# A change to a kernel

A Trainium2 kernel in raw Bass for eight cores. Each change is traced through the code before it is run; then its result is given, and at the end why.

## The inputs

From the reference program:

~~~python
kernel_name = 'mk_recurrent_d1_jaxref_2048_06e6ce'
~~~

The reference program's inputs, by name, type and shape, before any split over the cores:

~~~text
L0_attn_x: float32 [4, 4096, 2048]
L0_attn_Wq: float32 [2048, 2048]
L0_attn_Wk: float32 [2048, 2048]
L0_attn_Wv: float32 [2048, 2048]
L0_attn_Wo: float32 [2048, 2048]
L0_ffn_shared_w1: float32 [2, 2048, 1408]
L0_ffn_shared_b1: float32 [2, 1408]
L0_ffn_shared_w2: float32 [2, 1408, 2048]
L0_ffn_shared_b2: float32 [2, 2048]
L0_ffn_routed_w1: float32 [16, 2048, 1408]
L0_ffn_routed_b1: float32 [16, 1408]
L0_ffn_routed_w2: float32 [16, 1408, 2048]
L0_ffn_routed_b2: float32 [16, 2048]
L0_ffn_centroids: float32 [16, 2048]
L0_ffn_bias: float32 [16]
~~~

## The kernel

This version passes the check below. Parts that the changes do not touch are left out, as marked.

~~~python
import numpy as np
import ml_dtypes
from contextlib import ExitStack
import concourse.bass as bass
import concourse.mybir as mybir
from concourse.bass_utils import run_bass_kernel_spmd
F32 = mybir.dt.float32
BF16 = mybir.dt.bfloat16
I32 = mybir.dt.int32
AF = mybir.ActivationFunctionType
ALU = mybir.AluOpType
AX = mybir.AxisListType
D = 2048
# ... lines 14 to 17 left out
NT = 16
NTA = 20
H = 16
# ... lines 21 to 41 left out
    def sem(self, name):
        if name not in self.h:
            self.h[name] = self.ctx.enter_context(self.nc.semaphore(name))
            self.c[name] = 0
        return self.h[name]
    def inc(self, name, instr, k):
        instr.then_inc(self.sem(name), k)
        self.c[name] += k
# ... lines 50 to 53 left out
def build_program():
# ... lines 55 to 57 left out
    wqk = nc.dram_tensor("wqk", [2 * H * 128, DC * 128], F32, kind="ExternalInput").ap()
# ... lines 59 to 76 left out
    qt_d = nc.dram_tensor("qt_d", [NT * 128, H * 128], BF16, kind="Internal").ap()
    kt_d = nc.dram_tensor("kt_d", [NTA * 128, H * 128], BF16, kind="Internal").ap()
# ... lines 79 to 88 left out
    L = Ledger(nc, gctx)
# ... lines 90 to 92 left out
    stats = gctx.enter_context(nc.sbuf_tensor("stats", [128, NTA, 2], F32))
# ... lines 94 to 175 left out
    with ExitStack() as p1:
# ... lines 177 to 234 left out
        def _(v):
            prol(v)
            def normalise(tt):
                v.wait_ge(L.sem("p1_sd"), tt + 1)
                v.reciprocal(out=stats[:, tt, 1:2], in_=sdb[tt % 2][:])
                v.tensor_copy(out=stats[:, tt, 0:1], in_=mv[tt % 2][:, 0:1])
                v.drain()
# ... lines 242 to 246 left out
                i = v.tensor_scalar(out=xn32[tt % 3][:], in0=xb[tt % 3][:],
                                    scalar1=stats[:, tt, 0:1], scalar2=stats[:, tt, 1:2],
                                    op0=ALU.subtract, op1=ALU.mult)
                L.inc("p1_xn", i, 1)
            for tt in range(NTA):
# ... lines 252 to 254 left out
                v.drain()
# ... lines 256 to 261 left out
            v.drain()
# ... lines 263 to 296 left out
    with ExitStack() as p2:
# ... lines 298 to 304 left out
        units = [(hp, g, part) for part in range(2) for hp in range(H // 2)
                 for g in range(4 + part)]
        NPR = H
        pair_of = [part * (H // 2) + hp for hp, g, part in units]
        last_of = [max(u for u in range(len(units)) if pair_of[u] == k) for k in range(NPR)]
        @block.sync
        def _(sy):
# ... lines 312 to 316 left out
            for u, (hp, g, part) in enumerate(units):
                sy.wait_ge(L.sem("p2_rt"), u + 1)
                dst = kt_d if part else qt_d
                for x in range(2):
                    for k in range(2):
                        to = bass.AP(dst.tensor,
                                     (g * 512 + x * 64) * (H * 128) + (2 * hp + k) * 128,
                                     [[H * 128, 64], [128 * H * 128, 4], [1, 128]])
# ... lines 325 to 353 left out
        def _(v):
            prol(v)
            v.wait_ge(L.sem("p2_tb"), 32)
            for u, (hp, g, part) in enumerate(units):
# ... lines 358 to 360 left out
                for x, tt in ((0, tE), (1, tO)):
                    v.wait_ge(L.sem("p2_mm"), 2 * u + x + 1)
                    v.scalar_tensor_tensor(out=tt[0][:], in0=psq[u % 3][x][:], scalar=scale,
                                           in1=cs, op0=ALU.mult, op1=ALU.mult)
                    i = v.scalar_tensor_tensor(out=tt[1][:], in0=psq[u % 3][x][:], scalar=scale,
                                               in1=sn, op0=ALU.mult, op1=ALU.mult)
                L.inc("p2_ev", i, 1)
                v.drain()
# ... lines 369 to 372 left out
                i = v.tensor_tensor(out=rot[u % 3][1][:], in0=tE[1][:], in1=tO[0][:], op=ALU.add)
                L.inc("p2_rt", i, 1)
                v.drain()
        barrier(["p2_tb", "p2_mm", "p2_ev", "p2_rt", "p2_qw0", "p2_qw1", "p2_qw2"])
    with pv as pr:
# ... lines 378 to 420 left out
        def _(v):
            prol(v)
            v.tensor_tensor(out=sc[:], in0=sgr[:], in1=bc(bplane[:], [[0, NT], [1, 16]]),
                            op=ALU.add)
            v.drain()
            for r in range(KR):
                src = sc if r == 0 else cur[(r - 1) % 2]
                v.reduce_max(out=mr[:, r, :], in_=src[:], axis=AX.X)
                v.drain()
                v.tensor_tensor(out=eq[:], in0=src[:], in1=bc(mr[:, r, :], [[1, NT], [0, 16]]),
                                op=ALU.is_equal)
                v.drain()
                v.tensor_tensor(out=cand[:], in0=eq[:], in1=rev_b, op=ALU.mult)
                v.drain()
                v.reduce_max(out=mi[:], in_=cand[:], axis=AX.X)
                v.drain()
                v.tensor_tensor(out=oh[r][:], in0=cand[:], in1=bc(mi[:], [[1, NT], [0, 16]]),
                                op=ALU.is_equal)
                v.drain()
                if r < KR - 1:
                    v.scalar_tensor_tensor(out=cur[r % 2][:], in0=oh[r][:], scalar=-3e38,
                                           in1=src[:], op0=ALU.mult, op1=ALU.add)
                    v.drain()
            v.tensor_tensor(out=mk0[:], in0=oh[0][:], in1=oh[1][:], op=ALU.add)
            v.tensor_tensor(out=mk1[:], in0=oh[2][:], in1=oh[3][:], op=ALU.add)
            v.drain()
            i = v.tensor_tensor(out=mkb[:], in0=mk0[:], in1=mk1[:], op=ALU.add)
            L.inc("r_mk", i, 1)
            v.tensor_tensor(out=mkf[:], in0=mk0[:], in1=mk1[:], op=ALU.add)
            v.tensor_tensor(out=ms[0][:], in0=mr[:, 0, :], in1=mr[:, 1, :], op=ALU.add)
            v.drain()
            v.tensor_tensor(out=ms[1][:], in0=ms[0][:], in1=mr[:, 2, :], op=ALU.add)
            v.drain()
            v.tensor_tensor(out=ms[0][:], in0=ms[1][:], in1=mr[:, 3, :], op=ALU.add)
            v.drain()
            v.tensor_single_scalar(out=ms[1][:], in_=ms[0][:], scalar=1e-8, op=ALU.max)
            v.drain()
            v.reciprocal(out=rec[:], in_=ms[1][:])
            v.drain()
            v.tensor_tensor(out=gate[:], in0=mr[:], in1=bc(rec[:], [[0, KR], [1, NT]]),
                            op=ALU.mult)
            v.tensor_tensor(out=tmp3[:], in0=sc[:], in1=mkf[:], op=ALU.mult)
            v.drain()
            i = v.tensor_tensor(out=gm[:], in0=tmp3[:], in1=bc(rec[:], [[1, NT], [0, 16]]),
                                op=ALU.mult)
# ... lines 466 to 469 left out
            v.drain()
            for t_ in range(1, NT):
                v.tensor_tensor(out=off[:, t_, :], in0=off[:, t_ - 1, :],
                                in1=tot_s[:, t_ - 1, :], op=ALU.add)
                v.drain()
            v.tensor_tensor(out=nex[:], in0=off[:, NT - 1, :], in1=tot_s[:, NT - 1, :],
                            op=ALU.add)
            v.drain()
            v.tensor_tensor(out=bcmp[:], in0=bc(nex[:], [[1, 16], [0, NK]]), in1=kio_b,
                            op=ALU.is_gt)
            v.drain()
            v.reduce_sum(out=blk[:], in_=bcmp[:], axis=AX.X)
            v.drain()
            v.tensor_copy(out=cum[0][:], in_=blk[:])
            v.drain()
            for k in range(4):
                st = 1 << k
                a, b = cum[k % 2], cum[(k + 1) % 2]
                v.tensor_tensor(out=b[:, st:], in0=a[:, st:], in1=a[:, :16 - st], op=ALU.add)
                v.tensor_copy(out=b[:, :st], in_=a[:, :st])
                v.drain()
            v.tensor_tensor(out=base[:], in0=cum[0][:], in1=blk[:], op=ALU.subtract)
            v.tensor_tensor(out=slot[:], in0=pspre[:], in1=off[:], op=ALU.add)
            v.tensor_tensor(out=ecmp[:], in0=bc(cum[0][:], [[0, NBK], [1, 16]]), in1=bio_b,
                            op=ALU.is_le)
            v.drain()
            v.scalar_tensor_tensor(out=tmp3[:], in0=bc(base[:], [[0, NT], [1, 16]]),
                                   scalar=float(BT), in1=slot[:], op0=ALU.mult, op1=ALU.add)
            v.reduce_sum(out=eb[:], in_=ecmp[:], axis=AX.X)
            v.drain()
            for r in range(KR):
                v.tensor_tensor(out=oh[r][:], in0=oh[r][:], in1=tmp3[:], op=ALU.mult)
            v.drain()
            for r in range(KR):
                v.reduce_sum(out=slf[:, r, :], in_=oh[r][:], axis=AX.X)
            v.drain()
# ... lines 506 to 508 left out
            v.drain()
# ... lines 510 to 512 left out
            v.tensor_scalar(out=bidf[:], in0=widf[:], scalar1=128.0, scalar2=pcol,
                            op0=ALU.mult, op1=ALU.add)
            v.drain()
            v.memset(chg[:, NA:NA + 1], 1.0)
            v.drain()
            i = v.tensor_copy(out=bidx[:], in_=bidf[:])
            L.inc("r_bi", i, 1)
            v.scalar_tensor_tensor(out=eb[:], in0=chg[:], scalar=-SKIP, in1=bidf[:],
                                   op0=ALU.mult, op1=ALU.add)
            v.drain()
            v.tensor_single_scalar(out=widf[:], in_=eb[:], scalar=SKIP, op=ALU.add)
            v.drain()
            i = v.tensor_copy(out=widx[:], in_=widf[:])
            L.inc("r_wi", i, 1)
        def prefix_counts(t):
            t.wait_ge(L.sem("r_mk"), 1)
            i = t.matmul(pspre[:].rearrange("p t e -> p (t e)"), upb[:],
                         mkb[:].rearrange("p t e -> p (t e)"), start=True, stop=True)
            L.inc("r_pre", i, 1)
            i = t.matmul(pstot[:].rearrange("p t e -> p (t e)"), ones2[:],
                         mkb[:].rearrange("p t e -> p (t e)"), start=True, stop=True)
            L.inc("r_pre", i, 1)
        def gates_T(t, q4):
            if q4 == 0:
                t.wait_ge(L.sem("r_gm"), 1)
            for k in range(4):
                i = t.transpose(out=psgt[:, k * 128:(k + 1) * 128],
                                in_=gm[:, q4 * 4 + k, :], identity=iden32[:])
            L.inc("r_gt", i, 1)
        @block.tensor
        def _(t):
            prol(t)
            for gv in range(4 * NTA):
                do, tt = divmod(gv, NTA)
                if tt == 0:
                    t.wait_ge(L.sem(f"v_wd{do % 2}"), 32 * (do // 2 + 1))
                if gv == 12:
                    prefix_counts(t)
                if gv in (16, 20, 24, 28):
                    if gv > 16:
                        t.wait_ge(L.sem("r_gte"), (gv - 16) // 4)
                    gates_T(t, (gv - 16) // 4)
                if gv >= 3:
                    t.wait_ge(L.sem("v_ev"), gv - 2)
                for dc in range(DC):
                    i = t.matmul(psv[gv % 3][:], xnT_sl(tt, dc), wvb[do % 2][:, dc, :],
                                 start=(dc == 0), stop=(dc == DC - 1))
                L.inc("v_mm", i, 1)
        @block.scalar
        def _(s):
            prol(s)
            for gv in range(4 * NTA):
                if gv in (17, 21, 25, 29):
                    q4 = (gv - 17) // 4
                    s.wait_ge(L.sem("r_gt"), q4 + 1)
                    i = s.copy(out=GTb[0:16, q4 * 512:(q4 + 1) * 512], in_=psgt[:])
                    L.inc("r_gte", i, 1)
                s.wait_ge(L.sem("v_mm"), gv + 1)
                if gv >= 4:
                    s.wait_ge(L.sem(f"v_st{gv % 4}"), 16 * (gv // 4))
                i = s.copy(out=vstg[gv % 4][:], in_=psv[gv % 3][:])
                L.inc("v_ev", i, 1)
        @block.gpsimd
        def _(g):
            prol(g)
            g.memset(zerf[:], 0.0)
            i = g.memset(zer[:], 0)
            L.inc("r_z", i, 1)
            g.wait_ge(L.sem("r_z"), 1)
            i = g.dma_start(out=inv_d.rearrange("(p c) o -> p (c o)", p=128), in_=zer[:])
            L.inc("r_zd", i, 16)
            i = g.dma_start(out=sg_d.rearrange("(p c) o -> p (c o)", p=128), in_=zerf[:])
            L.inc("r_zd", i, 16)
            g.wait_ge(L.sem("r_zd"), 32)
            g.wait_ge(L.sem("r_sl"), 1)
            for r in range(KR):
                for t_ in range(NT):
                    i = g.indirect_dma_start(
                        out=inv_d,
                        out_offset=bass.IndirectOffsetOnAxis(ap=slot_i[:, r, t_:t_ + 1], axis=0),
                        in_=tokid[:, t_:t_ + 1], in_offset=None)
                    L.inc("r_sct", i, 16)
            g.wait_ge(L.sem("v_mm"), NTA)
            load_wv(g, 2)
            g.wait_ge(L.sem("v_mm"), 2 * NTA)
            load_wv(g, 3)
# ... lines 599 to 611 stand in the diff
                L.inc(f"v_st{gv % 4}", i, 16)
            sy.wait_ge(L.sem("r_gte"), 4)
            i = sy.dma_start(out=gtb_d, in_=GTb[:])
            L.inc("r_gtd", i, 16)
            sy.wait_ge(L.sem("r_sct"), L.n("r_sct"))
            with nc.allow_non_contiguous_dma(reason="one token number per row"):
                i = sy.dma_start(out=inv_s[:],
                                 in_=inv_d.rearrange("(c p) o -> p (c o)", p=128))
            L.inc("r_inv", i, 16)
        barrier(["r_inv", "r_wi", "r_gtd", "v_st0", "v_st1",
                 "v_st2", "v_st3", "v_xt"])
    sC.close()
    sB.close()
    sA.close()
    sW = ExitStack()
    w1A = [sW.enter_context(nc.sbuf_tensor(f"w1A_{g}", [128, DC, 128 * (hi - lo)], BF16))
           for g, (lo, hi) in enumerate(W1G)]
    with ExitStack() as p4:
        def buf(name, shape, dt):
            return p4.enter_context(nc.sbuf_tensor(name, shape, dt))
        wo_s = buf("wo_s", [128, H, D], BF16)
        masks = buf("masks", [128, 25, 128], BF16)
        kts = [buf(f"kts{i}", [128, H * 128], BF16) for i in range(6)]
        vs = [buf(f"vs{i}", [128, D], BF16) for i in range(6)]
        qts = [buf(f"qts{i}", [128, H * 128], BF16) for i in range(2)]
        sst = [buf(f"sst{i}", [128, 512], BF16) for i in range(3)]
        aoT = [buf(f"aoT{i}", [128, H, 128], BF16) for i in range(2)]
        pa = [buf(f"pa{i}", [128, 640], BF16) for i in range(2)]
        pan = [buf(f"pan{i}", [128, 640], BF16) for i in range(2)]
        ptb = [buf(f"ptb{i}", [128, 640], BF16) for i in range(2)]
        negm = [buf(f"negm{i}", [128, 1], F32) for i in range(2)]
        smx = [buf(f"smx{i}", [128, 1], F32) for i in range(2)]
        rcx = [buf(f"rcx{i}", [128, 1], F32) for i in range(2)]
        pss = [p4.enter_context(nc.psum_tensor(f"pss{i}", [128, 1024], F32)) for i in range(2)]
        pspt = [p4.enter_context(nc.psum_tensor(f"pspt{i}", [128, 1024], BF16)) for i in range(2)]
        psao = p4.enter_context(nc.psum_tensor("psao", [128, 512], F32))
        psw = p4.enter_context(nc.psum_tensor("psw", [128, 512], F32))
        NU = NT * H
        WLAG = 20
        @block.sync
        def _(sy):
            prol(sy)
            def load_q(qt):
                if qt >= 2:
# ... lines 656 to 668 stand in the diff
                i = sy.dma_start(out=s_d[qt * 128:(qt + 1) * 128, do * 512:(do + 1) * 512],
# ... lines 670 to 683 stand in the diff
                if w >= 0 and w % 4 == 3 and w < NU:
                    store(w // 4)
        @block.gpsimd
        def _(g_):
# ... lines 688 to 701 stand in the diff
                    in_offset=bass.IndirectOffsetOnAxis(ap=bidx[:, k:k + 1], axis=0))
                L.inc("r_b1", i, 16)
            for r in range(KR):
                for t_ in range(NT):
                    i = g_.indirect_dma_start(
                        out=sg_d,
                        out_offset=bass.IndirectOffsetOnAxis(ap=slot_i[:, r, t_:t_ + 1], axis=0),
                        in_=gate[:, r, t_:t_ + 1], in_offset=None)
                    L.inc("r_sgs", i, 16)
            g_.wait_ge(L.sem("r_sgs"), L.n("r_sgs"))
            with nc.allow_non_contiguous_dma(reason="one gate per row"):
                i = g_.dma_start(out=gate_s[:], in_=sg_d.rearrange("(c p) o -> p (c o)", p=128))
            L.inc("r_sgl", i, 16)
        def ntb_v(n):
            return (n + 2) // 3
        def ntb_a(n):
            return n - ntb_v(n)
        @block.tensor
        def _(t):
            prol(t)
            def scores(u):
# ... lines 723 to 729 stand in the diff
                for d in range(5):
                    t.matmul(pss[u % 2][:, d * 128:(d + 1) * 128],
                             qts[qt % 2][:, h * 128:(h + 1) * 128],
                             kts[(qt + d) % 6][:, h * 128:(h + 1) * 128],
                             start=(d == 0 or d == 4), stop=False)
                dlist = range(5) if qt < 4 else (0, 4)
                tc = min(qt, 4)
                for d in dlist:
                    last_b0 = (d == max(x for x in dlist if x < 4))
                    i = t.matmul(pss[u % 2][:, d * 128:(d + 1) * 128], idenb[:],
                                 masks[:, tc * 5 + d, :],
                                 start=False, stop=(last_b0 or d == 4))
                L.inc("a_smm", i, 1)
            def transposes(j):
                t.wait_ge(L.sem("a_pan"), j + 1)
                if j >= 2:
                    t.wait_ge(L.sem("a_pte"), ntb_a(j - 1))
                    t.wait_ge(L.sem("a_ptv"), ntb_v(j - 1))
                for d in range(5):
                    i = t.transpose(out=pspt[j % 2][:, d * 128:(d + 1) * 128],
                                    in_=pan[j % 2][:, d * 128:(d + 1) * 128],
                                    identity=idenb[:])
                L.inc("a_tmm", i, 1)
            def values(j):
# ... lines 754 to 759 stand in the diff
                    i = t.matmul(psao[:, 0:128], vs[(qt + d) % 6][:, h * 128:(h + 1) * 128],
                                 ptb[j % 2][:, d * 128:(d + 1) * 128],
                                 start=(d == 0), stop=(d == 4))
                L.inc("a_avm", i, 1)
            def project(w):
                qt, i16 = divmod(w, 16)
                do, q4 = divmod(i16, 4)
                if w == 0:
                    t.wait_ge(L.sem("a_wo"), L.n("a_wo"))
                if i16 == 0:
                    t.wait_ge(L.sem("a_aoe"), H * (qt + 1))
                if q4 == 0 and w >= 4:
                    t.wait_ge(L.sem("a_sev"), w // 4)
                for h2 in range(4 * q4, 4 * q4 + 4):
                    i = t.matmul(psw[:], aoT[qt % 2][:, h2, :], wo_s[:, h2, do * 512:(do + 1) * 512],
                                 start=(h2 == 0), stop=(h2 == H - 1))
                L.inc("a_wmm", i, 1)
            t.wait_ge(L.sem("a_mk"), 16)
            for u in range(NU + WLAG):
                if u < NU:
                    scores(u)
                if 0 <= u - 2 < NU:
                    transposes(u - 2)
                if u >= WLAG:
                    project(u - WLAG)
                if 0 <= u - 3 < NU:
                    values(u - 3)
        @block.vector
        def _(v):
            prol(v)
            for u in range(NU + WLAG):
                if u < NU:
                    v.wait_ge(L.sem("a_smm"), u + 1)
                    i = v.reduce_max(out=negm[u % 2][:], in_=pss[u % 2][:, 0:640],
                                     axis=AX.X, negate=True)
                    L.inc("a_mx", i, 1)
                j = u - 2
                if 0 <= j < NU and j % 3 == 0:
                    v.wait_ge(L.sem("a_tmm"), j + 1)
                    if j >= 2:
                        v.wait_ge(L.sem("a_avm"), j - 1)
                    i = v.tensor_copy(out=ptb[j % 2][:], in_=pspt[j % 2][:, 0:640])
                    L.inc("a_ptv", i, 1)
                j = u - 1
                if 0 <= j < NU:
                    v.wait_ge(L.sem("a_ex"), j + 1)
                    v.reciprocal(out=rcx[j % 2][:], in_=smx[j % 2][:])
                    v.drain()
                    if j >= 2:
                        v.wait_ge(L.sem("a_tmm"), j - 1)
                    i = v.tensor_single_scalar(out=pan[j % 2][:], in_=pa[j % 2][:],
                                               scalar=rcx[j % 2][:, 0:1], op=ALU.mult)
                    L.inc("a_pan", i, 1)
                w = u - WLAG
                if w >= 0 and w % 4 == 3:
                    e = w // 4
                    v.wait_ge(L.sem("a_wmm"), w + 1)
                    if e >= 3:
                        v.wait_ge(L.sem(f"a_st{e % 3}"), 16 * (e // 3))
                    i = v.tensor_copy(out=sst[e % 3][:], in_=psw[:])
                    L.inc("a_sev", i, 1)
        @block.scalar
        def _(s):
            prol(s)
            for u in range(NU + WLAG):
                j = u - 4
                if 0 <= j < NU:
                    qt, h = divmod(j, H)
                    s.wait_ge(L.sem("a_avm"), j + 1)
                    if h == 0 and qt >= 2:
                        s.wait_ge(L.sem("a_wmm"), 16 * (qt - 1))
                    i = s.copy(out=aoT[qt % 2][:, h, :], in_=psao[:, 0:128])
                    L.inc("a_aoe", i, 1)
                j = u - 2
                if 0 <= j < NU and j % 3:
                    s.wait_ge(L.sem("a_tmm"), j + 1)
                    if j >= 2:
                        s.wait_ge(L.sem("a_avm"), j - 1)
                    i = s.copy(out=ptb[j % 2][:], in_=pspt[j % 2][:, 0:640])
                    L.inc("a_pte", i, 1)
# ... lines 840 to 853 left out
    with ExitStack() as p5:
# ... lines 855 to 868 left out
        def _(g_):
# ... lines 870 to 872 left out
            def load_x(n):
                if n >= 2:
                    g_.wait_ge(L.sem("p5_tr"), 2 * (n - 1))
                b = seq[n][1]
                i = g_.indirect_dma_start(
                    out=xg[n % 2][:], out_offset=None, in_=xnr_d,
                    in_offset=bass.IndirectOffsetOnAxis(ap=inv_s[:, b:b + 1], axis=0))
                L.inc(f"p5_xg{n % 2}", i, 16)
# ... lines 881 to 898 left out
            load_x(0)
            for n in range(NBK):
# ... lines 901 to 903 left out
                if n + 1 < NBK:
                    load_x(n + 1)
# ... lines 906 to 973 left out
        def _(v):
# ... lines 975 to 981 left out
            for n in range(NBK):
# ... lines 983 to 985 left out
                for do in range(4):
# ... lines 987 to 991 left out
                    i = v.tensor_single_scalar(
                        out=ystg[do // 2][:, do % 2 * 512:(do % 2 + 1) * 512],
                        in_=psy[gy % 3][:], scalar=gate_s[:, b:b + 1], op=ALU.mult)
# ... lines 995 to 1007 left out
    NM = 16
    NACC = 6
    order = []
    for m in range(NM):
# ... lines 1012 to 1015 left out
    with ExitStack() as p6:
# ... lines 1017 to 1020 left out
        acc = [buf(f"acc{i}", [128, D], F32) for i in range(NACC)]
        x6 = [buf(f"x6_{i}", [128, D], F32) for i in range(2)]
# ... lines 1023 to 1029 left out
        def stored(z):
            p = z // NT
            return 16 * len([y for y in range(p * NT, z + 1) if y % NACC == z % NACC])
        def gathers(z):
            return 16 * sum(3 if y < NT else 1 for y in range(z + 1) if y % NACC == z % NACC)
        def freed(eng, z):
            if z >= NACC:
                name = "f_as" if z - NACC < NT else "f_ow"
                eng.wait_ge(L.sem(f"{name}{z % NACC}"), stored(z - NACC))
        @block.gpsimd
        def _(g_):
            prol(g_)
            def gather(z, r):
                q = z % NACC
                if r == 0:
                    freed(g_, z)
                elif r < 3:
                    g_.wait_ge(L.sem(f"f_yg{q}"), gathers(z) - 16 * (3 - r))
                else:
                    g_.wait_ge(L.sem(f"f_al{q}"),
                               16 * len([y for y in range(NT, z + 1) if y % NACC == q]))
                i_ = z % NT
                i = g_.indirect_dma_start(
                    out=acc[q][:], out_offset=None, in_=y_d,
                    in_offset=bass.IndirectOffsetOnAxis(ap=slot_i[:, r, i_:i_ + 1], axis=0),
                    compute_op=ALU.bypass if r == 0 else ALU.add)
                L.inc(f"f_yg{q}", i, 16)
            i = g_.dma_start(out=b2b[:], in_=b2h)
            L.inc("f_b2", i, 16)
            for m in range(NT // 2 + 1):
                for mm, r in ((m, 0), (m - 1, 2), (m, 1)):
                    if 0 <= mm < NT // 2:
                        gather(2 * mm, r)
                        gather(2 * mm + 1, r)
            for g in range(4):
                g_.wait_ge(L.sem("f_hmm"), FCN * 7 + W1G[g][1])
                i = g_.dma_start(out=w1A[g][:].rearrange("p dc f -> p (dc f)"),
                                 in_=w1t[g][128:256, :])
                L.inc(f"w1A{g}", i, 16)
            for do in range(4):
                g_.wait_ge(L.sem("f_ymm"), 8 * 7 + 2 * (do + 1))
                i = g_.dma_start(out=w2A[do][:].rearrange("p fc d -> p (fc d)"),
                                 in_=w2t[do][128:256, :])
                L.inc(f"w2A{do}", i, 16)
            for z in range(NT, 2 * NT):
                gather(z, 3)
        @block.tensor
        def _(t):
            prol(t)
            def first(m):
                p = m // 8
                t.wait_ge(L.sem(f"f_xt{m % 2}"), 16 * (m // 2 + 1))
                for g, (lo, hi) in enumerate(W1G):
                    t.wait_ge(L.sem(f"w1A{g}"), 16 * (nA + 1 + p))
                    for fc in range(lo, hi):
                        gh = m * FCN + fc
                        if gh >= 4:
                            t.wait_ge(L.sem("f_hev"), gh - 3)
                        for dc in range(DC):
                            i = t.matmul(psf[gh % 4][:, :256],
                                         w1A[g][:, dc, (fc - lo) * 128:(fc - lo + 1) * 128],
                                         xt[m % 2][:, dc, :], start=(dc == 0), stop=(dc == DC - 1))
                        L.inc("f_hmm", i, 1)
            def second(m):
                p, j = divmod(m, 8)
                t.wait_ge(L.sem("f_hev"), FCN * (m + 1))
                if m == 0:
                    t.wait_ge(L.sem("f_b2"), 16)
                    t.wait_ge(L.sem("f_gt"), 16)
                for do in range(4):
                    t.wait_ge(L.sem(f"w2A{do}"), 16 * (nA + 1 + p))
                    for hf in range(2):
                        gy = 8 * m + 2 * do + hf
                        if gy >= 4:
                            t.wait_ge(L.sem("f_yev"), gy - 3)
                        for fc in range(FCN):
                            i = t.matmul(psz[gy % 4][:], hS[m % 2][:, fc, hf * 128:(hf + 1) * 128],
                                         w2A[do][:, fc, :], start=(fc == 0),
                                         stop=(fc == FCN - 1 and p == 1))
                        if p == 0:
                            tok0 = j * 256 + hf * 128
                            i = t.matmul(psz[gy % 4][:], gtb[:, tok0:tok0 + 128],
                                         b2b[:, do * 512:(do + 1) * 512],
                                         start=False, stop=True)
                        L.inc("f_ymm", i, 1)
            for what, m in order:
                if what == "F":
                    first(m)
                else:
                    second(m)
        @block.scalar
        def _(s):
# ... lines 1122 to 1128 stand in the diff
            s.wait_ge(L.sem("f_nm"), 1)
            todo = []
            for what, m in order:
                if what == "S":
                    if m >= NM // 2:
                        todo += [2 * m, 2 * m + 1]
                    continue
                if m >= 2:
                    s.wait_ge(L.sem("f_ymm"), 8 * (m - 1))
                for fc in range(FCN):
                    if fc in (2, 4, 6, 8) and todo:
                        silu(todo.pop(0))
                    gh = m * FCN + fc
                    s.wait_ge(L.sem("f_hmm"), gh + 1)
                    i = s.activation(out=hS[m % 2][:, fc, :], in_=psf[gh % 4][:, :256],
                                     func=AF.Relu, bias=b1s[:, m // 8, fc:fc + 1])
                    L.inc("f_hev", i, 1)
            for z in todo:
                silu(z)
        @block.vector
        def _(v):
            prol(v)
            i = v.scalar_tensor_tensor(out=nmr[:], in0=stats[:, 4:, 0], scalar=-1.0,
                                       in1=stats[:, 4:, 1], op0=ALU.mult, op1=ALU.mult)
            L.inc("f_nm", i, 1)
            def finish(z):
                a, i_ = acc[z % NACC], z - NT
                v.wait_ge(L.sem("f_si"), i_ + 1)
# ... lines 1157 to 1174 stand in the diff
                    for hf in range(2):
                        gy = 8 * m + 2 * do + hf
                        v.wait_ge(L.sem("f_ymm"), gy + 1)
                        a = acc[(2 * m + hf) % NACC][:, do * 512:(do + 1) * 512]
                        i = v.tensor_tensor(out=a, in0=psz[gy % 4][:], in1=a, op=ALU.add)
                        L.inc("f_yev", i, 1)
            todo = []
            for what, m in order:
                if what == "F":
                    for z in todo:
                        finish(z)
                    todo = []
                    prepare(2 * m)
                    prepare(2 * m + 1)
# ... lines 1189 to 1195 stand in the diff
        def _(sy):
            prol(sy)
            def rows(i_):
                return slice(i_ * 128, (i_ + 1) * 128)
            def load_xt(m):
                if m >= NM:
                    return
                if m >= 2:
                    sy.wait_ge(L.sem("f_hmm"), FCN * (m - 1))
                j = m % 8
                i = sy.dma_start(out=xt[m % 2][:].rearrange("p dc t -> p (dc t)"),
# ... lines 1207 to 1215 stand in the diff
            def load_s(i_):
                if i_ >= 2:
                    sy.wait_ge(L.sem("f_fin"), i_ - 1)
                i = sy.dma_start(out=s6[i_ % 2][:], in_=s_d[rows(i_), :])
                L.inc(f"f_s{i_ % 2}", i, 16)
            def store_acc(z):
                sy.wait_ge(L.sem("f_yev"), 8 * (z // 2 + 1))
                i = sy.dma_start(out=acc_d[rows(z), :], in_=acc[z % NACC][:])
                L.inc(f"f_as{z % NACC}", i, 16)
            def load_acc(z):
                freed(sy, z)
                sy.wait_ge(L.sem(f"f_as{(z - NT) % NACC}"), stored(z - NT))
                i = sy.dma_start(out=acc[z % NACC][:], in_=acc_d[rows(z - NT), :])
                L.inc(f"f_al{z % NACC}", i, 16)
            def store_out(z):
                sy.wait_ge(L.sem("f_fin"), z - NT + 1)
                i = sy.dma_start(out=outh[rows(z - NT), :], in_=acc[z % NACC][:])
                L.inc(f"f_ow{z % NACC}", i, 16)
            def finished(z):
                store_out(z)
                if z + 2 < 2 * NT:
                    load_x(z + 2)
                    load_s(z + 2 - NT)
            load_xt(0)
# ... lines 1240 to 1247 stand in the diff
                    for z in todo:
                        finished(z)
                    for z in todo:
# ... lines 1251 to 1259 stand in the diff
                        store_acc(z)
                        if z + NACC >= NT:
                            load_acc(z + NACC)
                    if m == NM // 2 - 1:
                        load_s(0)
                        load_s(1)
                else:
                    todo += [2 * m, 2 * m + 1]
            for z in todo:
                finished(z)
            for q in range(NACC):
                sy.wait_ge(L.sem(f"f_ow{q}"), L.n(f"f_ow{q}"))
    sW.close()
    sF.close()
    gctx.close()
    return nc
def _host_constants(hf):
    P0 = hf * 2048
    pos = np.maximum(P0 - HALO + np.arange(TK), 0).astype(np.float64)
    inv = 10000.0 ** (-(np.arange(0, DH, 2, dtype=np.float64)) / DH)
    ang = pos[None, :] * inv[:, None]
    c = np.cos(ang)
    sn = np.sin(ang)
    cosf = np.empty((128, TK), np.float32)
    sinf = np.empty((128, TK), np.float32)
    cosf[:64], cosf[64:] = c, c
    sinf[:64], sinf[64:] = sn, sn
    ii = np.arange(128)[:, None]
    jj = np.arange(128)[None, :]
    masks = np.zeros((128, 25, 128), np.float32)
    for tc in range(5):
        for d in range(5):
            m = np.zeros((128, 128), np.float32)
            if d == 0:
                m[~(jj > ii) * np.ones((128, 128), bool)] = 0.0
                m = np.where(jj > ii, 0.0, -1e9).astype(np.float32)
            elif d == 4:
                m = np.where(jj <= ii, 0.0, -1e9).astype(np.float32)
            if hf == 0 and tc < 4 and tc + d <= 3:
                m[:] = -1e9
            masks[:, tc * 5 + d, :] = m
    masksb = masks.reshape(128, 25 * 128)
    return cosf, sinf, masksb
def _expert_tables(w1, w2, b1):
    a1 = w1.reshape(NE, DC, 128, FF).transpose(0, 2, 1, 3)
    w1t = [np.ascontiguousarray(a1[:, :, :, lo * 128:hi * 128]).reshape(WROWS, -1)
           for lo, hi in W1G]
    a2 = w2.reshape(NE, FCN, 128, D).transpose(0, 2, 1, 3)
    w2t = [np.ascontiguousarray(a2[:, :, :, do * 512:(do + 1) * 512]).reshape(WROWS, -1)
           for do in range(4)]
    b1t = np.ascontiguousarray(b1.reshape(NE, FCN, 128).transpose(0, 2, 1)).reshape(WROWS, FCN)
    return w1t, w2t, b1t
def _route_constants():
    p = np.arange(128)
    upper = (p[:, None] < p[None, :]).astype(np.float32)
    rconst = np.zeros((128, 16 + NK + NBK + 1), np.float32)
    rconst[:, 0:16] = 16 - np.arange(16)
    rconst[:, 16:16 + NK] = BT * np.arange(NK)
    rconst[:, 16 + NK:16 + NK + NBK] = np.arange(NBK)
    rconst[:, 16 + NK + NBK] = 2 * 128 + p
    tokid = (p[:, None] + 128 * np.arange(NT)[None, :]).astype(np.int32)
    return upper, rconst, tokid
def prep_inputs(L0_attn_x, L0_attn_Wq, L0_attn_Wk, L0_attn_Wv, L0_attn_Wo,
                L0_ffn_shared_w1, L0_ffn_shared_b1, L0_ffn_shared_w2, L0_ffn_shared_b2,
                L0_ffn_routed_w1, L0_ffn_routed_b1, L0_ffn_routed_w2, L0_ffn_routed_b2,
                L0_ffn_centroids, L0_ffn_bias):
    x = np.ascontiguousarray(np.asarray(L0_attn_x, dtype=np.float32))
    wqk = np.concatenate([np.asarray(L0_attn_Wq, np.float32), np.asarray(L0_attn_Wk, np.float32)])
    wqk = wqk.reshape(H, 2, 64, 2, D).transpose(0, 3, 1, 2, 4)
    wqk = np.ascontiguousarray(wqk.reshape(2 * H, 128, DC, 128).transpose(0, 3, 2, 1)
                               .reshape(2 * H * 128, DC * 128))
    wvT = np.ascontiguousarray(np.asarray(L0_attn_Wv, np.float32).T)
    woT = np.ascontiguousarray(np.asarray(L0_attn_Wo, np.float32).T)
    w1 = np.concatenate([np.asarray(L0_ffn_shared_w1, np.float32),
                         np.asarray(L0_ffn_routed_w1, np.float32)], 0)
    w2 = np.concatenate([np.asarray(L0_ffn_shared_w2, np.float32),
                         np.asarray(L0_ffn_routed_w2, np.float32)], 0)
    b1 = np.concatenate([np.asarray(L0_ffn_shared_b1, np.float32),
                         np.asarray(L0_ffn_routed_b1, np.float32)], 0)
    w1t, w2t, b1t = _expert_tables(w1, w2, b1)
# ... lines 1340 to 1373 left out
~~~

## The check

Each version is built for the chip and then run in the instruction-level simulator with its race detector on. The run must end, and the outputs must be finite and agree with the reference within bounds. A version can fail by a data race, a semaphore race, a deadlock, NaN or inf, wrong values, a read of memory that it has not written, or a refusal by the build. The simulator fills memory that was never written with NaN and refuses most reads of bytes that still belong to an earlier tile.

## Change 1, to the kernel above

~~~diff
--- before.py
+++ after.py
@@ -599,13 +599,15 @@
         @block.sync
         def _(sy):
             prol(sy)
-            for j in range(NT // 2):
+            def store_xt(j):
                 i = sy.dma_start(
                     out=xnT_d[j * 128:(j + 1) * 128, :].rearrange("p (dc t) -> p dc t", dc=DC),
                     in_=xnT[:, :, j * 256:(j + 1) * 256])
                 L.inc("v_xt", i, 16)
             for gv in range(4 * NTA):
                 do, tt = divmod(gv, NTA)
+                if gv % 6 == 5 and 3 <= gv // 6 < 3 + NT // 2:
+                    store_xt(gv // 6 - 3)
                 sy.wait_ge(L.sem("v_ev"), gv + 1)
                 i = sy.dma_start(out=v_d[tt * 128:(tt + 1) * 128, do * 512:(do + 1) * 512],
                                  in_=vstg[gv % 4][:])
@@ -656,13 +658,16 @@
                     sy.wait_ge(L.sem("a_smm"), H * (qt - 1))
                 i = sy.dma_start(out=qts[qt % 2][:], in_=qt_d[qt * 128:(qt + 1) * 128, :])
                 L.inc(f"a_q{qt % 2}", i, 16)
-            def load_kv(kt):
+            def load_k(kt):
+                if kt >= 6:
+                    sy.wait_ge(L.sem("a_smm"), H * (kt - 5))
+                i = sy.dma_start(out=kts[kt % 6][:], in_=kt_d[kt * 128:(kt + 1) * 128, :])
+                L.inc(f"a_k{kt % 6}", i, 16)
+            def load_v(kt):
                 if kt >= 6:
                     sy.wait_ge(L.sem("a_avm"), H * (kt - 5))
-                i = sy.dma_start(out=kts[kt % 6][:], in_=kt_d[kt * 128:(kt + 1) * 128, :])
-                L.inc(f"a_kv{kt % 6}", i, 16)
                 i = sy.dma_start(out=vs[kt % 6][:], in_=v_d[kt * 128:(kt + 1) * 128, :])
-                L.inc(f"a_kv{kt % 6}", i, 16)
+                L.inc(f"a_v{kt % 6}", i, 16)
             def store(e):
                 qt, do = divmod(e, 4)
                 sy.wait_ge(L.sem("a_sev"), e + 1)
@@ -670,14 +675,19 @@
                                  in_=sst[e % 3][:])
                 L.inc(f"a_st{e % 3}", i, 16)
             load_q(0)
-            for kt in range(6):
-                load_kv(kt)
+            for kt in range(5):
+                load_k(kt)
+            for kt in range(5):
+                load_v(kt)
+            load_k(5)
             load_q(1)
+            load_v(5)
             for u in range(NU + WLAG + 4):
                 qt, i16 = divmod(u, 16)
                 if i16 == 4 and 1 <= qt < NT:
                     if qt + 5 < NTA:
-                        load_kv(qt + 5)
+                        load_k(qt + 5)
+                        load_v(qt + 5)
                     if qt + 1 < NT:
                         load_q(qt + 1)
                 w = u - WLAG - 2
@@ -688,14 +698,17 @@
             prol(g_)
             i = g_.dma_start(out=masks[:].rearrange("p a t -> p (a t)"), in_=maskh)
             L.inc("a_mk", i, 16)
+            g_.wait_ge(L.sem("a_smm"), 1)
             for h in range(H):
                 i = g_.dma_start(out=wo_s[:, h, :], in_=woT[h * 128:(h + 1) * 128, :])
                 L.inc("a_wo", i, 16)
+            g_.wait_ge(L.sem("a_smm"), 4 * H)
             for g in range(4):
                 i = g_.indirect_dma_start(
                     out=w1A[g][:].rearrange("p dc f -> p (dc f)"), out_offset=None, in_=w1t[g],
                     in_offset=bass.IndirectOffsetOnAxis(ap=widx[:, 0:1], axis=0))
                 L.inc(f"w1A{g}", i, 16)
+            g_.wait_ge(L.sem("a_smm"), 6 * H)
             for k in range(NBK):
                 i = g_.indirect_dma_start(
                     out=b1r[:, k, :], out_offset=None, in_=b1t,
@@ -723,7 +736,7 @@
                 qt, h = divmod(u, H)
                 if h == 0:
                     for kt in range(qt, qt + 5):
-                        t.wait_ge(L.sem(f"a_kv{kt % 6}"), 32 * (kt // 6 + 1))
+                        t.wait_ge(L.sem(f"a_k{kt % 6}"), 16 * (kt // 6 + 1))
                     t.wait_ge(L.sem(f"a_q{qt % 2}"), 16 * (qt // 2 + 1))
                 if u >= 2:
                     t.wait_ge(L.sem("a_ex"), u - 1)
@@ -754,6 +767,9 @@
                 qt, h = divmod(j, H)
                 t.wait_ge(L.sem("a_pte"), ntb_a(j + 1))
                 t.wait_ge(L.sem("a_ptv"), ntb_v(j + 1))
+                if h == 0:
+                    for kt in range(qt, qt + 5):
+                        t.wait_ge(L.sem(f"a_v{kt % 6}"), 16 * (kt // 6 + 1))
                 if j >= 1:
                     t.wait_ge(L.sem("a_aoe"), j)
                 for d in range(5):
@@ -1122,7 +1138,7 @@
             prol(s)
             def silu(z):
                 q = z % NACC
-                s.wait_ge(L.sem("f_yev"), 8 * (z // 2 + 1))
+                s.wait_ge(L.sem("f_xu"), z - NT + 1)
                 i = s.activation(out=acc[q][:], in_=acc[q][:], func=AF.Silu,
                                  bias=nmr[:, z - NT:z - NT + 1])
                 L.inc("f_si", i, 1)
@@ -1157,18 +1173,16 @@
                 v.wait_ge(L.sem(f"f_s{i_ % 2}"), 16 * (i_ // 2 + 1))
                 v.tensor_tensor(out=a[:], in0=a[:], in1=s6[i_ % 2][:], op=ALU.mult)
                 v.drain()
-                v.wait_ge(L.sem(f"f_x{z % 2}"), 16 * (z // 2 + 1))
                 i = v.tensor_tensor(out=a[:], in0=a[:], in1=x6[z % 2][:], op=ALU.add)
                 L.inc("f_fin", i, 1)
             def prepare(z):
                 v.wait_ge(L.sem(f"f_yg{z % NACC}"), gathers(z))
-                if z < NT:
-                    v.wait_ge(L.sem(f"f_x{z % 2}"), 16 * (z // 2 + 1))
-                    i = v.scalar_tensor_tensor(out=acc[z % NACC][:], in0=x6[z % 2][:],
-                                               scalar=stats[:, z + 4, 1:2],
-                                               in1=acc[z % NACC][:],
-                                               op0=ALU.mult, op1=ALU.add)
-                    L.inc("f_xu", i, 1)
+            def add_x(z):
+                v.wait_ge(L.sem(f"f_x{z % 2}"), 16 * ((z - NT) // 2 + 1))
+                i = v.scalar_tensor_tensor(out=acc[z % NACC][:], in0=x6[z % 2][:],
+                                           scalar=stats[:, z - NT + 4, 1:2],
+                                           in1=acc[z % NACC][:], op0=ALU.mult, op1=ALU.add)
+                L.inc("f_xu", i, 1)
             def add_products(m):
                 v.drain()
                 for do in range(4):
@@ -1189,7 +1203,12 @@
                 else:
                     add_products(m)
                     if m >= NM // 2:
-                        todo += [2 * m, 2 * m + 1]
+                        for z in todo:
+                            finish(z)
+                        v.drain()
+                        add_x(2 * m)
+                        add_x(2 * m + 1)
+                        todo = [2 * m, 2 * m + 1]
             for z in todo:
                 finish(z)
         @block.sync
@@ -1207,9 +1226,7 @@
                                  in_=xnT_d[j * 128:(j + 1) * 128, :])
                 L.inc(f"f_xt{m % 2}", i, 16)
             def load_x(z):
-                if 2 <= z < NT + 2:
-                    sy.wait_ge(L.sem("f_xu"), z - 1)
-                elif z >= NT + 2:
+                if z >= NT + 2:
                     sy.wait_ge(L.sem("f_fin"), z - NT - 1)
                 i = sy.dma_start(out=x6[z % 2][:], in_=x_own[rows(z % NT), :])
                 L.inc(f"f_x{z % 2}", i, 16)
@@ -1240,8 +1257,8 @@
             load_xt(1)
             i = sy.dma_start(out=gtb[:], in_=gtb_d)
             L.inc("f_gt", i, 16)
-            load_x(0)
-            load_x(1)
+            load_x(NT)
+            load_x(NT + 1)
             todo = []
             for what, m in order:
                 if what == "F":
@@ -1251,9 +1268,6 @@
                         if z + NACC < 2 * NT:
                             load_acc(z + NACC)
                     todo = []
-                    if m < NM // 2:
-                        load_x(2 * m + 2)
-                        load_x(2 * m + 3)
                     load_xt(m + 2)
                 elif m < NM // 2:
                     for z in (2 * m, 2 * m + 1):
~~~

### Trace

1. Hunks in diff order:
- Line 599: the eight `xnT_d` stores become `store_xt(j)`, called inside the `gv` loop on sync; semaphore `v_xt`.
- Line 656: `load_kv` splits into `load_k` (semaphores `a_k0..5`, gate `a_smm`) and `load_v` (`a_v0..5`, gate `a_avm`); buffers `kts`, `vs`.
- Line 670: prologue order becomes k0-4, v0-4, k5, q1, v5.
- Line 688: three waits on `a_smm` are added on gpsimd, before `wo_s`, `w1A` and `b1r`.
- Lines 723 and 754: scores wait on `a_k`; values wait on `a_v` when `h == 0`.
- Line 1122: `silu` waits on `f_xu` instead of `f_yev`.
- Line 1157: the x addition moves from `prepare` (first pass) to `add_x` (second pass); `finish` loses its `f_x` wait.
- Lines 1189 to 1251: vector finishes `todo` and adds x after `add_products`; `load_x` runs only for z from 16.

2. Are all eight `xnT_d` stores still issued? `gv % 6 == 5 and 3 <= gv // 6 < 3 + NT // 2` holds at gv = 23, 29, ..., 65, giving j = 0..7, and gv runs to 79. `v_xt` therefore still ends at 128, and the phase's `barrier([... "v_xt"])` covers it. In this phase's printed code `xnT` is only read, by the matmuls through `xnT_sl`. The stores have no wait of their own, so they cannot hold sync up for ever.

3. Can `load_k(kt)` overwrite keys still in use? Slot kt%6 held kt-6, whose last reader is query tile qt = kt-6. For kt = 6 the gate is `a_smm >= 16`, reached by unit 15, the last of qt 0. For kt = 19 it is 16*14 = 224, the last unit of qt 13, which is the last reader of key 13. The increment sits on the last mask matmul of the unit, and the Trainium skill's TensorE page states that matmuls complete in program order. The key reads are finished.

4. Values: kt = 6 waits `a_avm >= 16`, the values of j = 0..15, all of qt 0; kt = 19 waits 224. The increment is on the final matmul of `values(j)`. This is the correct last reader of `vs`.

5. Do the wait values match the counts? Each `a_k` and `a_v` semaphore now gets one 16 per load. At qt 0, tiles 0..4 want 16. At qt 2, tile 6 wants 32 on `a_k0`. At qt 15, tile 19 wants 16*(3+1) = 64 on slot 1, which has loads 1, 7, 13, 19 = 64. Only one DMA per semaphore is in flight: load 6 is issued after `a_smm` 16, long after load 0 was awaited in scores(0). For `vs`, values(0) waits on v0..v4 before any read, and v5 is waited for at j = 16. Later heads of a tile follow in the same queue.

6. Can the new waits close a cycle? Sync at u = 16qt+4 issues k(qt+5), which needs `a_smm` 16qt, then v(qt+5), which needs `a_avm` 16qt. Tensor reaches values(16qt-1) at iteration 16qt+2, before scores(16qt+16) first asks for key qt+5. The stores issued earlier by sync concern w = u-22, older work. `load_q(1)` lies before the loop, so scores(16) has it. No cycle appears.

7. Gpsimd: masks are issued first, so tensor's `a_mk` wait is met; scores(0) needs nothing else from gpsimd and gives `a_smm` 1. All sixteen `wo_s` loads are then issued before the wait for 64. `project(0)` at iteration 20 waits for 256 on `a_wo`, which those loads supply. Waits for 64 and 96 are met at units 63 and 95. No printed wait in tensor, vector or scalar needs `w1A`, `b1r` or the gate scatter during attention. The scatter still has its own `r_sgs` wait before `gate_s` is read.

8. Do old names survive? `a_kv` has no remaining printed user. The barrier after attention is in left-out lines, so its list cannot be read. Six more semaphores are added. A full total cannot be formed from the printed lines; the printed names leave room below the 256 on the core, of which some are reserved.

9. Last phase, first pass. `prepare(z)` now only waits `f_yg >= gathers(z)`; `add_products` begins with `v.drain()` and reads `acc` after that wait. `store_acc` waits `f_yev` 8*(z//2+1), the last writer of the slot. Nothing printed still waits for `f_xu` in this pass, since `load_x` dropped its branch. The saved partial lacks x, to be added later.

10. Second pass values. `add_x(16)` uses `stats[:, 4, 1:2]`, the same column that z = 0 used, and `x_own[rows(0)]`. The sum x*rstd + products then meets bias `nmr[:, 0:1]`, so the mathematics only changes order of addition. The shape and operand kinds are those of the removed instruction.

11. Is `x6` guarded? `load_x(16)` and `(17)` raise `f_x0`, `f_x1` to 16; `add_x(16)` waits 16*(0//2+1) = 16. `load_x(18)` waits `f_fin >= 1`, finish(16). `add_x(18)` waits 32. `load_x(30)` waits `f_fin` 13 = finish(28); `add_x(30)` waits 16*8 = 128, and even z from 16 to 30 are eight loads. `finish(z)` reads the same slot later on vector, after `add_x(z)` awaited the load, and the next load needs that finish.

12. Same-engine dependency: `add_x` reads what `add_products` wrote. The Trainium skill's VectorE page warns that program order alone does not make such a read safe. The explicit `v.drain()` stands between them, after any finishes. The two `add_x` calls use different `acc` slots. Scalar's `silu` waits `f_xu` z-15, attached to `add_x(z)` itself; `finish` waits `f_si`. In `finish` the remaining drain still separates multiply and addition.

13. Does `add_x` waiting on loads close a cycle? The lines that build `order` are left out; `hS` has two buffers, and first(m) reuse waits `f_ymm` 8*(m-1), so a lag of one is taken. S(8) adds x for 16, 17. In F(10) scalar runs silu(16) at fc 2, vector finishes 16, 17, and sync's `finished(16)` loads 18. S(9) then finds 18 loaded. At the end, with that lag, S(14) adds 28, 29; S(15) finishes them, needing silu(28), which scalar reaches in its final `todo`; sync's final loop stores 28 and loads 30, and add_x(30) proceeds. Without the inner `finish(z)` loop add_x(30) would starve, but that loop precedes it. A lag of zero also works.

14. Could scalar block tensor? silu(16) within F(10) needs add_x(16) from S(8), which tensor issued before F(10) and for which the `x6` load was made at the start. F(11)'s silu(18) needs load 18, issued by sync on F(10) before `load_xt(12)` blocks. Progress is kept.

15. Weighing: every printed hazard closes. The riskiest access is `add_x` on `acc` and `x6`, closed by `v.drain()` and the `f_x` wait, with its release by `f_fin`. What remains is left-out code: `order` and the attention barrier. The forecast is a pass.

Verdict before the run: it passes the check (chance of passing: 90 in 100).

### Result

The version passed the check. It also gave the right result on a Trainium2 chip.

## Why change 1 passed

A near version deadlocked:

~~~text
DeadlockException: Deadlock detected!
simulate(): machine quiescent with 5 timeline(s) still parked — deadlock:
  Core 0: DVE waits for SP, SP waits for DVE.
  Core 0: DVE is stuck at I-50772 (EventSemaphore, just before kernel.py:1182): f_x0 (Sem240) is 16 and must be >= 32. SP I-51083 (DMACopy, kernel.py:1229) would add 16, but comes 3 instructions after I-51080, where SP is stuck; 6 more instructions would add to it.
  Core 0: SP is stuck at I-51080 (EventSemaphore, just before kernel.py:1247): f_fin (Sem243) is 0 and must be >= 1. DVE I-50780 (TensorTensor, kernel.py:1176) would add 1, but comes 8 instructions after I-50772, where DVE is stuck; 15 more instructions would add to it.
[cut]
~~~

From that version to this one:

~~~diff
--- before.py
+++ after.py
@@ -1204,8 +1204,10 @@
                     add_products(m)
                     if m >= NM // 2:
+                        for z in todo:
+                            finish(z)
                         v.drain()
                         add_x(2 * m)
                         add_x(2 * m + 1)
-                        todo += [2 * m, 2 * m + 1]
+                        todo = [2 * m, 2 * m + 1]
             for z in todo:
                 finish(z)
~~~

The place most likely to break is the two-slot ring `x6`. `load_x(18)` reuses the slot of tile 16, so sync holds it until `f_fin` reaches 1, which `finish(16)` gives. `add_x(18)` waits until `f_x0` reaches 16*((18-16)//2+1) = 32, which `load_x(18)` gives. Vector must therefore issue `finish(16)` before `add_x(18)`.

The added loop `for z in todo: finish(z)`, followed by `todo = [2 * m, 2 * m + 1]`, fixes that order at every second-pass S step. In the near version `finish` ran only at an F step or after the loop. There DVE stopped at I-50772 with `f_x0` 16, needing 32, while SP stopped at I-51080 with `f_fin` 0, needing 1. That wait is the one in `store_out(16)`, which `finished(16)` places ahead of `load_x(18)`. The releasing I-50780 stood behind DVE's stuck wait, and I-51083 behind SP's. So no F step lay between S(8) and S(9) on vector.

In this version vector runs `add_products(m)` first, which raises `f_yev`, so tensor can go on to the next F. There scalar's `silu(todo.pop(0))` supplies the `f_si` that `finish(16)` awaits. The rule comes from the code: both queues execute in order, and the message confirms the cycle.

The trace in hindsight. The forecast was right. Step 13 decided it by naming the inner `finish(z)` loop, though on a guessed `order`. Its claim "S(9) then finds 18 loaded" is false: in the run no F separates S(8) from S(9), so load 18 follows the `finish(16)` issued inside S(9). For the same reason vector finishes 16 and 17 in S(9), not in F(10) as step 13 has it. Its "Without the inner `finish(z)` loop add_x(30) would starve" names too late a tile: the near version already stuck at add_x(18).

Step 14's placing of silu(18) in F(11) falls with the same guess: with S(8) and S(9) side by side, 18 joins scalar's `todo` before the F step that runs silu(16), and that step can pop up to four tiles. Step 8 rested on the left-out attention barrier; the pass settles that doubt. Step 15 closes `add_x` with the drain, the `f_x` wait and `f_fin`, and does not name the loop.

To carry over. When an addition on a queue starts to wait for a load into a two-slot ring, check that the same queue issues the release of that slot's earlier tile before the wait, for consecutive steps with no intervening flush as well.
